# A change to a kernel

A Trainium2 kernel in raw Bass. Each change is traced through the code before it is run; then its result is given, and at the end why.

## The kernel

This version passes the check below. Parts that the changes do not touch are left out, as marked.

~~~python
import concourse.bass as bass
from concourse import mybir
from contextlib import ExitStack
F32 = mybir.dt.float32
BF16 = mybir.dt.bfloat16
ALU = mybir.AluOpType
ACT = mybir.ActivationFunctionType
AX = mybir.AxisListType
B, DIMS, L, D = 8, 4, 750, 64
TOK = B * L
ROUNDS = 8
HALF = L // 2
CH = 125
NC = TOK // CH
BC = L // CH
NH = 8
HP = NH // 2
NE, HID = 8, 256
# ... lines 19 to 22 left out
FULL = L // TILE
LASTN = L - FULL * TILE
LROWS = -(-LASTN // QUADS)
NT = FULL + 1
# ... lines 27 to 29 left out
VC = D + 1
VCH = 120
EC = 500
def reversed_half(buf, b):
    a = buf[64:128, b, L - 1:L]
    return bass.AP(a.tensor, a.offset, [list(a.ap[0]), [-HALF, 2], [-1, HALF]])
def on_scalar(i, j):
    return j < SCALAR_SHARE[i % len(SCALAR_SHARE)]
def keep_warm(pe, bank, idle, count):
    for _ in range(count):
        pe.matmul(bank[:, 0:HALF], idle[:, 0, 0:128], idle[:, 1, 0:HALF], start=True, stop=True)
def build(nc, A, out):
    scratch_qk = nc.dram_tensor("scratch_qk", (B * HP, 128, 3 * L), F32, kind="Internal").ap()
    scratch_ks = nc.dram_tensor("scratch_ks", (NH * 3, TOK), BF16, kind="Internal").ap()
    scratch_v = nc.dram_tensor("scratch_v", (TOK, 2 * NH * D), F32, kind="Internal").ap()
    whole = ExitStack()
    with whole:
        def sbuf(ctx, name, shape, dt=F32):
            return ctx.enter_context(nc.sbuf_tensor(name, shape, dt))
        def psum(ctx, name, shape):
            return ctx.enter_context(nc.psum_tensor(name, shape, F32))
        def semaphore(ctx, name):
            return ctx.enter_context(nc.semaphore(name))
        hx = sbuf(whole, "hx", [CH, NC, D])
        of_acc = sbuf(whole, "of_acc", [CH, BC + NC, D])
        ob_acc = sbuf(whole, "ob_acc", [128, 1 + B, HALF])
# ... lines 56 to 59 left out
        phase_tokens(nc, A, sbuf, psum, semaphore, hx, of_acc, ob_acc, ident, window, select, vinit,
                     scratch_qk, scratch_ks, scratch_v)
        phase_attend(nc, sbuf, psum, semaphore, of_acc, ob_acc, ident, window, select, vinit,
                     scratch_qk, scratch_ks, scratch_v)
        phase_feed(nc, A, out, sbuf, psum, semaphore, hx, of_acc, ob_acc, ident)
def layernorm(nc, vec, link, src, mean, var, cen, sq, var_ready, std_ready, level):
# ... lines 66 to 68 left out
    link(vec.tensor_tensor(cen, src, mean[:, :].unsqueeze(2).to_broadcast([n, c, D]), ALU.subtract))
# ... lines 70 to 74 left out
def phase_tokens(nc, A, sbuf, psum, semaphore, hx, of_acc, ob_acc, ident, window, select, vinit,
                 scratch_qk, scratch_ks, scratch_v):
    with ExitStack() as ctx:
# ... lines 78 to 83 left out
        with ExitStack() as inner:
            x10 = sbuf(inner, "x10", [10, B, L])
            x7 = sbuf(inner, "x7", [7, TOK])
            state = sbuf(inner, "state", [128, B, L + 2])
            last = sbuf(inner, "last", [128, B, L + 2])
# ... lines 89 to 99 left out
            with nc.Block() as block:
                @block.sync
                def _(sp):
                    sp.dma_start(x10[:, :, :], A["x10"].rearrange("k (b l) -> k b l", b=B)).then_inc(loaded, 16)
                    sp.dma_start(w1b[:, :], A["w1b"]).then_inc(loaded, 16)
                    sp.dma_start(w2b[:, :], A["w2b"]).then_inc(loaded, 16)
                    sp.dma_start(w4d[:, :], A["w4d"]).then_inc(loaded, 16)
                    sp.dma_start(w3b[:, :], A["w3b"]).then_inc(loaded, 16)
                    sp.dma_start(x7[:, :], A["x7"]).then_inc(loaded, 16)
                    sp.dma_start(ident[:, :], A["ident"]).then_inc(loaded, 16)
                    sp.dma_start(window[:, :], A["window"]).then_inc(loaded, 16)
                    sp.dma_start(select32[:, :, :], A["select"].rearrange("r (a p) -> r a p", a=2)).then_inc(loaded, 16)
                    sp.dma_start(vinit[:, :], A["vinit"]).then_inc(loaded, 16)
                    sp.wait_ge(loaded, 16 * NLOAD)
                @block.gpsimd
                def _(pool):
# ... lines 116 to 118 left out
                    pool.memset(last[:, :, L:L + 1], 0.0).then_inc(zeroed, 1)
# ... lines 120 to 122 left out
                def _(pe):
# ... lines 124 to 127 left out
                    def into(b, h):
                        return ps[b % 4][:, h, 0:HALF]
                    for b in range(B):
                        if b >= 4:
                            pe.wait_ge((kept_act, kept_vec)[b % 2], (b - 4) // 2 + 1)
                        for h in range(2):
                            mm = pe.matmul(into(b, h), w1b[:, :], x10[:, b, h * HALF:(h + 1) * HALF],
                                           start=True, stop=True)
                        mm.then_inc(summed, 1)
                    with pe.Fori(1, ROUNDS) as t:
                        for b0 in range(0, B, 4):
                            for b in range(b0, b0 + 4):
                                pe.wait_ge((kept_act, kept_vec)[b % 2], t * 4 + (b // 2 - 1))
                                for h in range(2):
                                    pe.matmul(into(b, h), w1b[:, :], x10[:, b, h * HALF:(h + 1) * HALF],
                                              start=True, stop=False)
                            for b in range(b0, b0 + 4):
                                pe.wait_ge((kept_act, kept_vec)[b % 2], t * 4 - 3 + b // 2)
                                for h in range(2):
                                    mm = pe.matmul(into(b, h), w2b[:, :], state[:, b, h * HALF:(h + 1) * HALF],
                                                   start=False, stop=True)
                                mm.then_inc(summed, 1)
                    pe.wait_ge(kept_act, 4 * ROUNDS)
                    pe.wait_ge(kept_vec, 4 * ROUNDS)
                    for g in range(NC // 8):
                        for k in range(8):
# ... lines 154 to 157 left out
                            mm = pe.matmul(dst, x7[:, CH * c:CH * c + CH], w3b[:, :], start=False, stop=True)
                        mm.then_inc(mixed, 1)
                def two(buf, lo, p0=0, p1=128):
                    return lambda b: buf[p0:p1, b, lo:lo + L].rearrange("p (h c) -> p h c", h=2)
                @block.scalar
                def _(act):
                    act.wait_ge(zeroed, 3)
                    for b in range(0, B, 2):
                        act.wait_ge(summed, b + 1)
                        act.activation(two(state, 1)(b), ps[b % 4][:, :, 0:HALF], ACT.Relu).then_inc(kept_act, 1)
                    with act.Fori(1, ROUNDS - 1) as t:
                        for b in range(0, B, 2):
                            act.wait_ge(summed, t * B + b + 1)
                            act.activation(two(state, 1)(b), ps[b % 4][:, :, 0:HALF], ACT.Relu).then_inc(kept_act, 1)
                    for b in range(0, B, 2):
                        act.wait_ge(summed, (ROUNDS - 1) * B + b + 1)
                        act.activation(two(last, 2, 0, 64)(b), ps[b % 4][0:64, :, 0:HALF], ACT.Relu)
                        act.activation(reversed_half(last, b), ps[b % 4][64:128, :, 0:HALF],
# ... lines 176 to 181 left out
                def _(vec):
                    vec.wait_ge(zeroed, 3)
                    vec.wait_ge(loaded, 16 * NLOAD)
                    vec.tensor_copy(select[:, :, :], select32[:, :, :])
                    for b in range(1, B, 2):
                        vec.wait_ge(summed, b + 1)
                        vec.tensor_scalar(two(state, 1)(b), ps[b % 4][:, :, 0:HALF], 0.0, None, ALU.max).then_inc(kept_vec, 1)
                    with vec.Fori(1, ROUNDS - 1) as t:
                        for b in range(1, B, 2):
                            vec.wait_ge(summed, t * B + b + 1)
                            vec.tensor_scalar(two(state, 1)(b), ps[b % 4][:, :, 0:HALF], 0.0, None,
                                              ALU.max).then_inc(kept_vec, 1)
                    for b in range(1, B, 2):
                        vec.wait_ge(summed, (ROUNDS - 1) * B + b + 1)
                        vec.tensor_scalar(two(last, 2, 0, 64)(b), ps[b % 4][0:64, :, 0:HALF], 0.0, None, ALU.max)
                        vec.tensor_scalar(reversed_half(last, b), ps[b % 4][64:128, :, 0:HALF], 0.0, None,
                                          ALU.max).then_inc(kept_vec, 1)
                    for g in range(1, NC // 8, 2):
                        vec.wait_ge(mixed, g + 1)
                        vec.tensor_scalar(h1[:, 8 * g:8 * g + 8, :],
                                          ps[g // 2][0:CH, 1, :].rearrange("p (k d) -> p k d", k=8),
                                          0.0, None, ALU.max).then_inc(mixed_vec, 1)
        with ExitStack() as inner:
            mean = sbuf(inner, "mean", [CH, NC])
            var = sbuf(inner, "var", [CH, NC])
# ... lines 207 to 222 stand in the diff
            pv = [psum(inner, f"pv{k}", [128, 512]) for k in range(2)]
            weights = semaphore(inner, "weights")
            chain = semaphore(inner, "chain_b")
            var_ready = semaphore(inner, "var_ready")
            std_ready = semaphore(inner, "std_ready")
            norm_ready = semaphore(inner, "norm_ready")
            twice_ready = semaphore(inner, "twice_ready")
            turned = semaphore(inner, "turned")
            xt_act = semaphore(inner, "xt_act")
            xt_vec = semaphore(inner, "xt_vec")
            ks_sum = semaphore(inner, "ks_sum")
            ks_kept = semaphore(inner, "ks_kept")
            part_act = semaphore(inner, "part_act")
            part_vec = semaphore(inner, "part_vec")
            q_sum = semaphore(inner, "q_sum")
# ... lines 238 to 244 stand in the diff
            v_made = semaphore(inner, "v_made")
            v_stored = [semaphore(inner, f"v_stored{k}") for k in range(2)]
            ks_stored = [semaphore(inner, f"ks_stored{k}") for k in range(3)]
            NV = TOK // VCH
            QCRED = 2 * HP + 2
            KS_AT = (4, 12)
# ... lines 251 to 258 stand in the diff
                    sp.dma_start(wkt[:, :], A["wkt"]).then_inc(weights, 16)
                    parts = scratch_ks.rearrange("(h k) t -> h k t", k=3)
                    with sp.Fori(0, B) as b:
                        for p in range(HP):
                            n = b * HP + p
                            sp.wait_ge(k_made, n + 1)
                            sp.wait_ge(nq_made, n + 1)
                            sp.sem_inc(turn_b, 1)
                            sp.dma_start(scratch_qk[bass.ds(n, 1), :, :].rearrange("o p c -> (o p) c"),
# ... lines 268 to 274 stand in the diff
                            sp.dma_start(parts[:, k, :], kparts[:, k % 2, :]).then_inc(ks_stored[k], 16)
                    for k in range(2):
                        sp.wait_ge(qk_stored[k], 8 * B * HP + 16)
                        sp.wait_ge(v_stored[k], 8 * NV)
                    for k in range(3):
# ... lines 280 to 286 stand in the diff
                    for g in range(NC // 4):
                        if g >= 2:
                            pe.wait_ge((xt_act, xt_vec)[g % 2], g // 2)
                        for k in range(4):
                            tr = pe.transpose(pt[g % 2][:, k * CH:(k + 1) * CH],
                                              twice[:, 4 * g + k, :, :].rearrange("p a d -> p (a d)"), ident[0:CH, 0:CH])
                        tr.then_inc(turned, 1)
# ... lines 294 to 329 stand in the diff
                    act.sem_inc(qk_stored[0], 16)
                    act.sem_inc(qk_stored[1], 16)
                    act.wait_ge(var_ready, 1)
                    act.activation(var[:, :], var[:, :], ACT.Sqrt).then_inc(std_ready, 1)
                    act.wait_ge(norm_ready, 1)
                    act.copy(twice[:, :, 1, :], twice[:, :, 0, :]).then_inc(twice_ready, 1)
# ... lines 336 to 341 stand in the diff
                            act.mul(qk[p % 2][:, 2, :], qk[p % 2][:, 1, :], -0.5).then_inc(nq_made, 1)
                    act.wait_ge(ks_kept, 2 * B)
                    act.copy(kparts[:, 0, :], ks32[:, :]).then_inc(part_act, 1)
                    act.wait_ge(part_vec, 1)
                    act.copy(kparts[:, 1, :], ks32[:, :]).then_inc(part_act, 1)
                    act.wait_ge(part_vec, 2)
                    act.wait_ge(ks_stored[0], 16)
                    act.copy(kparts[:, 0, :], ks32[:, :]).then_inc(part_act, 1)
                @block.vector
                def _(vec):
                    links = [0]
                    def link(ins):
                        links[0] += 1
                        ins.then_inc(chain, 1)
                        vec.wait_ge(chain, links[0])
                    layernorm(nc, vec, link, h1[:, :, :], mean, var, cen[:, :, :], twice[:, :, 1, :], var_ready, std_ready, 1)
                    link(vec.tensor_tensor(twice[:, :, 0, :], cen[:, :, :],
                                           var[:, :].unsqueeze(2).to_broadcast([CH, NC, D]), ALU.mult))
                    vec.tensor_tensor(hx[:, :, :], h1[:, :, :], twice[:, :, 0, :], ALU.add).then_inc(norm_ready, 1)
# ... lines 361 to 370 stand in the diff
                            vec.wait_ge(qk_stored[p % 2], b * (8 * HP) + (p // 2 + 1) * 16)
                            vec.tensor_scalar(qk[p % 2][:, 0, :], xt[:, bass.ds(b * L, L)], wkc[:, p:p + 1], None,
                                              ALU.mult).then_inc(k_made, 1)
                            vec.wait_ge(q_sum, n + 1)
# ... lines 375 to 386 stand in the diff
                            vec.wait_ge(part_act, k + 1)
                            vec.tensor_tensor(ks32[:, :], ks32[:, :], kparts[:, k, :], ALU.subtract).then_inc(part_vec, 1)
def phase_attend(nc, sbuf, psum, semaphore, of_acc, ob_acc, ident, window, select, vinit,
                 scratch_qk, scratch_ks, scratch_v):
    with ExitStack() as ctx:
        ring = sbuf(ctx, "ring", [128, RING, QUADS, L])
        qk = [sbuf(ctx, f"qk{k}", [128, 3, L]) for k in range(2)]
        ksum = [sbuf(ctx, f"ksum{k}", [6, L], BF16) for k in range(2)]
        vb = [sbuf(ctx, f"vb{k}", [CH, BC, 2, D]) for k in range(2)]
        vbs = sbuf(ctx, "vbs", [CH, BC, 2, D])
        ex = [sbuf(ctx, f"ex{k}", [128, L]) for k in range(2)]
        ext = sbuf(ctx, "ext", [CH, BC, 2, L + 2])
        vf = [sbuf(ctx, f"vf{k}", [128, 2, VC]) for k in range(3)]
        zero = sbuf(ctx, "zero", [6, 512], BF16)
        rz = sbuf(ctx, "rz", [CH, BC, 2])
        part = sbuf(ctx, "part", [CH, BC, 2, D])
        sc = [psum(ctx, f"sc{k}", [128, 2, 512]) for k in range(2)]
        pv = psum(ctx, "pvf", [128, 2, 512])
        ob = psum(ctx, "ob", [128, 512])
        tr = psum(ctx, "tr", [128, 512])
        vset = semaphore(ctx, "vset")
        turn_c = semaphore(ctx, "turn_c")
        qk_in = [semaphore(ctx, f"qk_in{k}") for k in range(2)]
        vf_in = [semaphore(ctx, f"vf_in{k}") for k in range(3)]
        vf_used = semaphore(ctx, "vf_used")
# ... lines 412 to 423 left out
        def pairs(eng, body):
            with eng.Fori(0, B) as b:
                with eng.Fori(0, HP // 2) as g:
                    for par in range(2):
                        body(b * HP + g * 2 + par, b, g * 2 + par, par, b * (HP // 2) + g, b + (1 if par else g))
        def tiles(eng, n, body):
            body(n * NT + 1, 0, 0, n * STEPS, 0, "first")
            with eng.Fori(0, (FULL - 1) // 2) as u:
# ... lines 432 to 438 left out
        with nc.Block() as block:
            @block.sync
            def _(sp):
                sp.wait_ge(vset, 2)
                def tile(T, t, s0, G, par, kind, b, hp):
                    k = 2 if kind == "last" else par
                    sp.wait_ge(vf_used, T + 1)
                    sp.sem_inc(turn_c, 1)
                    rows = LROWS if kind == "last" else TILE
                    for j in range(QUADS if kind == "last" else 1):
                        cnt = min(rows, LASTN - rows * j) if kind == "last" else TILE
                        for h in range(2):
                            p0 = 32 * j + h
                            sp.dma_start(vf[k][p0:p0 + 2 * cnt - 1:2, h, 0:D],
                                         scratch_v[bass.ds(b * L + s0 + rows * j, cnt),
                                                   bass.ds(hp * 2 * D + h * D, D)]).then_inc(vf_in[k], 16)
                pairs(sp, lambda n, b, hp, par, m, back: tiles(sp, n, lambda *a: tile(*a, b, hp)))
            @block.gpsimd
            def _(pool):
                def load(n, b, hp, par, m, back):
                    pool.wait_ge(ob_made, n + 2)
                    pool.dma_start(qk[par][:, :, :].rearrange("p k l -> p (k l)"),
                                   scratch_qk[bass.ds(n, 1), :, :].rearrange("o p c -> (o p) c")).then_inc(qk_in[par], 16)
                    pool.dma_start(ksum[par][:, :],
                                   scratch_ks[bass.ds(hp * 6, 6), bass.ds(b * L, L)]).then_inc(qk_in[par], 16)
                    pool.dma_start(vb[par][:, :, :, :].rearrange("p c k d -> p c (k d)"),
                                   scratch_v[bass.ds(b * L, L), bass.ds(hp * 2 * D + NH * D, 2 * D)]
# ... lines 466 to 468 left out
            def _(pe):
                pe.wait_ge(vset, 2)
                def after(T, par, k, loads):
                    pe.wait_ge(ex_made, T + 1)
                    pe.wait_ge(vf_in[k], loads)
                    for c in range(BC):
                        mm = pe.matmul(pv[0:CH, c // 3, (c % 3) * 2 * VC:(c % 3 + 1) * 2 * VC],
# ... lines 476 to 478 left out
                    mm.then_inc(vf_used, 1)
                def turn(T, par, r):
                    pe.wait_ge(tr_kept, T * 2 + r + 1)
# ... lines 482 to 485 left out
                def backward(c, n):
# ... lines 487 to 490 left out
                    for k in range(2):
                        for h in range(2):
                            mm = pe.matmul(ob[64 * h:64 * h + 64, 0:HALF], vbs[:, c, k, :],
                                           ext[:, c, k, h * HALF:(h + 1) * HALF],
                                           start=(c + k == 0), stop=(c == BC - 1 and k == 1))
                    if c == BC - 1:
                        mm.then_inc(ob_made, 1)
                def tile(T, G, par, kind, npar, before, behind):
                    bank = sc[par]
                    for h in range(2):
                        pe.matmul(bank[:, h, 0:HALF], select[:, int(kind == "last"), :],
                                  ksum[npar][:, h * HALF:(h + 1) * HALF],
                                  start=True, stop=False, skip_group_check=True)
                    steps = members(kind)
                    for i, js in enumerate(steps):
                        pe.wait_ge(made_vec, G + i + 1)
                        pe.wait_ge(made_act, G + i + 1)
                        for h in range(2):
                            for j, s in js:
                                mm = pe.matmul(bank[32 * j:32 * j + 32, h, 0:HALF], window[:, 30 - 2 * i:62 - 2 * i],
                                               ring[:, i % RING, j, h * HALF:(h + 1) * HALF],
                                               start=False, stop=(i == len(steps) - 1 or (j, s + 1) == (QUADS - 1, LASTN)),
                                               skip_group_check=True)
                        mm.then_inc(ring_free, 1)
# ... lines 515 to 520 left out
                def open_sums():
                    for g in range(2):
                        pe.matmul(pv[0:CH, g, 0:3 * 2 * VC], zero[:, 0:CH], zero[:, 0:3 * 2 * VC],
                                  start=True, stop=False, skip_group_check=True)
                def pair(n, b, hp, npar, m, back):
# ... lines 526 to 530 left out
                    with pe.Fori(0, (FULL - 1) // 2) as u:
                        for r in range(2):
                            T = n * NT + (u * 2 + (2 + r))
                            tile(T, n * STEPS + u * (2 * ROWS) + (1 + r) * ROWS, 1 - r, "inner", npar,
                                 (T - 1, r, r, (n * (6 - r) + u + 1) * 32), None)
                    T = n * NT + FULL + 1
                    tile(T, n * STEPS + FULL * ROWS, FULL % 2, "last", npar, (T - 1, 0, 0, (n * 6 + 6) * 32), None)
                open_sums()
                for h in range(2):
                    mm = pe.matmul(sc[FULL % 2][:, h, 0:HALF], zero[:, 0:128], zero[:, 0:HALF], start=True, stop=True)
                mm.then_inc(ring_free, RING)
                pairs(pe, pair)
                N = B * HP
# ... lines 544 to 548 left out
            def keep_half(copy, r, s0, kind):
                src = tr[0:CH, 0:384].rearrange("p (c m k) -> p c m k", c=3, k=2)
                if kind == "last":
                    for k in range(2):
                        for c in range(3):
                            dst = ext[:, 3 * r + c, k, FULL * TILE:FULL * TILE + QUADS * LROWS]
                            x = copy(dst.rearrange("p (j i) -> p j i", j=QUADS),
                                     src[:, c, :, k].rearrange("p (j i) -> p j i", j=QUADS)[:, :, 0:LROWS])
                    return x
                for k in range(2):
                    x = copy(ext[:, 3 * r:3 * r + 3, k, bass.ds(s0, TILE)], src[:, :, :, k])
                return x
            @block.scalar
            def _(act):
# ... lines 563 to 567 left out
                def finish(par):
                    act.activation(ex[par][:, :].rearrange("p (h c) -> p h c", h=2), sc[par][:, :, 0:HALF],
                                   ACT.Exp, scale=-2.0 / D ** 0.5).then_inc(ex_made, 1)
                def keep(T, s0, kind):
                    act.wait_ge(tr_made, T * 2 + 2)
                    keep_half(act.copy, 1, s0, kind).then_inc(tr_kept, 1)
                def tile(T, s0, G, par, kind, npar, before):
                    rows = members(kind)
                    for i, js in enumerate(rows):
                        act.wait_ge(ring_free, G + i + 1)
                        for j, s in js:
                            if on_scalar(i, j):
                                x = act.activation(ring[:, i % RING, j, :], qk[npar][:, 0, :], ACT.Abs,
                                                   bias=qk[npar][:, 2, bass.ds(s0 + s, 1)], scale=0.5)
# ... lines 582 to 586 left out
                def pair(n, b, hp, npar, m, back):
                    act.wait_ge(qk_in[npar], (m + 1) * 48)
                    tile(n * NT + 1, 0, n * STEPS, 0, "first", npar, (n * NT, FULL * TILE, "last"))
                    with act.Fori(0, (FULL - 1) // 2) as u:
                        for r in range(2):
                            t = u * 2 + (1 + r)
                            T = n * NT + t + 1
                            tile(T, t * TILE, n * STEPS + t * ROWS, 1 - r, "inner", npar,
                                 (T - 1, (t - 1) * TILE, "inner"))
                    T = n * NT + FULL + 1
                    tile(T, FULL * TILE, n * STEPS + FULL * ROWS, FULL % 2, "last", npar,
                         (T - 1, (FULL - 1) * TILE, "inner"))
                pairs(act, pair)
                N = B * HP
# ... lines 601 to 604 left out
            def _(vec):
# ... lines 606 to 616 left out
                def keep(T, s0, kind):
                    vec.wait_ge(tr_made, T * 2 + 1)
# ... lines 619 to 622 left out
                def weigh(n, npar):
                    vec.wait_ge(vf_used, n * NT + 3)
                    for g in range(2):
                        sums = pv[0:CH, g, 0:3 * 2 * VC].rearrange("p (c k v) -> p c k v", c=3, k=2)
# ... lines 627 to 633 left out
                def forward(n, back):
                    for g in range(2):
                        for k in range(2):
                            sums = pv[0:CH, g, 0:3 * 2 * VC].rearrange("p (c k v) -> p c k v", c=3, k=2)
# ... lines 638 to 641 left out
                    mine = of_acc[:, bass.ds(back * BC, BC), :]
                    link(vec.tensor_tensor(mine, mine, part[:, :, 0, :], ALU.add), n * LINKS + 3)
                    link(vec.tensor_tensor(mine, mine, part[:, :, 1, :], ALU.add), n * LINKS + 4)
                def backward(n, back):
                    vec.wait_ge(ob_made, n + 3)
                    vec.wait_ge(ob_free, n + 1)
                    mine = ob_acc[:, bass.ds(back, 1), :].rearrange("p o c -> p (o c)")
                    vec.tensor_tensor(mine, mine, ob[:, 0:HALF], ALU.add).then_inc(ob_free, 1)
                def tile(s0, G, kind, npar, before, behind):
                    for i, js in enumerate(members(kind)):
                        vec.wait_ge(ring_free, G + i + 1)
                        for j, s in js:
                            if not on_scalar(i, j):
                                x = vec.tensor_scalar(ring[:, i % RING, j, :], qk[npar][:, 0, :],
                                                      qk[npar][:, 1, bass.ds(s0 + s, 1)],
                                                      qk[npar][:, 2, bass.ds(s0 + s, 1)], ALU.max, ALU.add)
# ... lines 658 to 664 left out
                def pair(n, b, hp, npar, m, back):
                    vec.wait_ge(qk_in[npar], (m + 1) * 48)
                    tile(0, n * STEPS, "first", npar, (n * NT, FULL * TILE, "last"), (n, back))
                    with vec.Fori(0, (FULL - 1) // 2) as u:
                        for r in range(2):
                            t = u * 2 + (1 + r)
                            tile(t * TILE, n * STEPS + t * ROWS, "inner", npar,
                                 (n * NT + t, (t - 1) * TILE, "inner"), None)
# ... lines 673 to 676 left out
                N = B * HP
# ... lines 678 to 681 left out
def phase_feed(nc, A, out, sbuf, psum, semaphore, hx, of_acc, ob_acc, ident):
    with ExitStack() as ctx:
        x2t = sbuf(ctx, "x2t", [128, TOK])
# ... lines 685 to 701 left out
        weights = semaphore(ctx, "weights_d")
# ... lines 703 to 705 left out
        with ExitStack() as inner:
# ... lines 707 to 709 left out
            twice = sbuf(inner, "twice_d", [CH, NC, 2, D])
            gt = sbuf(inner, "gt", [D, TOK])
# ... lines 712 to 731 left out
            xt_act = semaphore(inner, "xt_act_d")
            xt_vec = semaphore(inner, "xt_vec_d")
            gate_sum = semaphore(inner, "gate_sum")
            with nc.Block() as block:
                @block.sync
                def _(sp):
                    sp.dma_start(fant[:, :], A["fant"]).then_inc(weights, 16)
                    sp.dma_start(fb[:, :], A["fb"].partition_broadcast(CH)).then_inc(weights, 16)
                    sp.dma_start(wgt[:, :], A["wgt"]).then_inc(weights, 16)
                    sp.dma_start(bg[:, :], A["bg"].partition_broadcast(CH)).then_inc(weights, 16)
                    sp.dma_start(tri[:, :, :].rearrange("p a b -> p (a b)"),
                                 A["tri"].partition_broadcast(CH)).then_inc(weights, 16)
                    sp.dma_start(w1t[:, :, :].rearrange("p e m -> p (e m)"), A["w1t"]).then_inc(weights, 16)
                    sp.dma_start(b1c[:, :], A["b1c"]).then_inc(weights, 16)
                    sp.dma_start(w2t[:, :, :, :].rearrange("p e h d -> p (e h d)"), A["w2t"]).then_inc(weights, 16)
                    sp.dma_start(b2[:, :, :].rearrange("p e d -> p (e d)"),
                                 A["b2"].partition_broadcast(CH)).then_inc(weights, 16)
                    sp.wait_ge(weights, 16 * NW)
                @block.gpsimd
                def _(pool):
                    pool.wait_ge(weights, 16 * NW)
                    pool.tensor_copy(w1p[0][:, :, :], w1t[:, :, :]).then_inc(w1_split, 1)
                    pool.wait_ge(w1_split, 1)
                    pool.tensor_tensor(w1t[:, :, :], w1t[:, :, :], w1p[0][:, :, :], ALU.subtract).then_inc(w1_split, 1)
# ... lines 756 to 760 left out
                    pool.tensor_tensor(w1p[2][0:64, :, :], w1t[0:64, :, :], w1p[1][0:64, :, :],
                                       ALU.subtract).then_inc(w1_split, 1)
                @block.tensor
                def _(pe):
                    for g in range(B):
                        h = g // (B // 2)
                        for k in range(2 * 3):
                            b, q = 2 * (g % (B // 2)) + k // 3, k % 3
                            mm = pe.transpose((pa + [pg])[g][0:CH, D * k:D * k + D],
                                              ob_acc[64 * h:64 * h + 64, 1 + b, q * CH:(q + 1) * CH],
                                              ident[64 * h:64 * h + 64, 64 * h:64 * h + 64])
                        mm.then_inc(back_t, 1)
# ... lines 773 to 775 left out
                    for g in range(NC // 4):
                        if g >= 2:
                            pe.wait_ge((gt_act, gt_vec)[g % 2], g // 2)
                        for k in range(4):
                            mm = pe.transpose(pa[g % 2][0:D, k * CH:(k + 1) * CH], sg[:, 4 * g + k, :], ident[0:CH, 0:CH])
                        mm.then_inc(g_turned, 1)
                    pe.wait_ge(weights, 16 * NW)
                    pe.wait_ge(gt_act, NC // 8)
                    pe.wait_ge(gt_vec, NC // 8)
                    for g in range(NC // 8):
                        for k in range(8):
                            c = 8 * g + k
                            mm = pe.matmul(pa[g][0:CH, D * k:D * k + D], gt[:, c * CH:(c + 1) * CH], fant[:, :],
                                           start=True, stop=True)
                        mm.then_inc(y_sum, 1)
# ... lines 791 to 793 left out
                    for g in range(NC // 4):
                        if g >= 2:
                            pe.wait_ge((xt_act, xt_vec)[g % 2], g // 2)
                        for k in range(4):
                            mm = pe.transpose(pa[g % 2][:, k * CH:(k + 1) * CH],
                                              twice[:, 4 * g + k, :, :].rearrange("p a d -> p (a d)"), ident[0:CH, 0:CH])
                        mm.then_inc(turned, 1)
                    pe.wait_ge(xt_act, NC // 8)
                    pe.wait_ge(xt_vec, NC // 8)
                    for c in range(NC):
                        mm = pe.matmul(pg[0:CH, NE * c:NE * c + NE], x2t[0:D, c * CH:(c + 1) * CH], wgt[:, :],
                                       start=True, stop=True)
                    mm.then_inc(gate_sum, 1)
                @block.scalar
                def _(act):
                    act.wait_ge(o_made, 1)
                    act.activation(sg[:, :, :], o[:, :, :], ACT.Sigmoid, scale=1.702).then_inc(sg_made, 1)
                    for g in range(0, NC // 4, 2):
                        act.wait_ge(g_turned, g + 1)
                        act.copy(gt[:, 4 * CH * g:4 * CH * (g + 1)], pa[0][0:D, 0:4 * CH]).then_inc(gt_act, 1)
# ... lines 814 to 816 left out
                    act.copy(twice[:, :, 1, :], twice[:, :, 0, :]).then_inc(twice_ready, 1)
                    for g in range(0, NC // 4, 2):
                        act.wait_ge(turned, g + 1)
                        act.copy(x2t[:, 4 * CH * g:4 * CH * (g + 1)], pa[0][:, 0:4 * CH]).then_inc(xt_act, 1)
                @block.vector
                def _(vec):
# ... lines 823 to 841 left out
                    vec.wait_ge(weights, 16 * NW)
# ... lines 843 to 850 left out
                    vec.tensor_tensor(twice[:, :, 0, :], cen[:, :, :],
                                      var[:, :].unsqueeze(2).to_broadcast([CH, NC, D]), ALU.mult).then_inc(norm_ready, 1)
                    for g in range(1, NC // 4, 2):
                        vec.wait_ge(turned, g + 1)
                        vec.tensor_copy(x2t[:, 4 * CH * g:4 * CH * (g + 1)], pa[1][:, 0:4 * CH]).then_inc(xt_vec, 1)
# ... lines 856 to 858 left out
        with ExitStack() as inner:
            xc = sbuf(inner, "xc", [128, EC])
            x12 = [sbuf(inner, f"x12_{r}", [128, EC], BF16) for r in range(2)]
            x13 = [sbuf(inner, f"x13_{r}", [128, EC], BF16) for r in range(2)]
# ... lines 863 to 872 left out
            relu_act = semaphore(inner, "relu_act")
# ... lines 874 to 882 left out
            NQ = TOK // EC
# ... lines 884 to 886 left out
            with nc.Block() as block:
                @block.sync
                def _(sp):
                    with sp.Fori(0, NQ // 2) as it:
                        for r in range(2):
# ... lines 892 to 894 left out
                            sp.dma_start(view[bass.ds(q * EC, EC), :].rearrange("(c p) d -> p c d", p=CH),
# ... lines 896 to 899 left out
                def _(pool):
                    with pool.Fori(0, NQ // 2) as it:
                        for r in range(2):
# ... lines 903 to 910 left out
                            link(pool.tensor_copy(xc[:, :], x2t[:, bass.ds(q * EC, EC)]))
                            link(pool.tensor_copy(x12[r][:, :], xc[:, :]))
                            link(pool.tensor_tensor(xc[:, :], xc[:, :], x12[r][:, :], ALU.subtract))
                            link(pool.tensor_copy(x13[r][0:64, :], x12[r][0:64, :]))
                            link(pool.tensor_copy(x12[r][64:128, :], xc[64:128, :]))
                            link(pool.tensor_tensor(x13[r][64:128, :], xc[64:128, :], x12[r][64:128, :], ALU.subtract))
                @block.tensor
                def _(pe):
                    def ups(q, r):
                        pe.wait_ge(xc_split, q * XS + XS)
                        for e in range(NE):
                            pe.wait_ge(relu_act, q * (2 * NE) + (2 * e + 2))
                            for h in range(2):
                                for k, x in enumerate((x12[r], x12[r], x13[r])):
                                    mm = pe.matmul(pu[(2 * e + h) % 4][:, 0:EC], w1p[k][:, 2 * e + h, :], x[:, :],
                                                   start=(k == 0), stop=(k == 2))
                                mm.then_inc(up, 1)
                    def downs(q, r):
                        pe.wait_ge(relu_act, q * (2 * NE) + (2 * NE + 4))
                        for s in range(SUB):
                            pe.wait_ge(y_free, q * SUB + (s + 1))
                            for e in range(NE):
                                for h in range(2):
                                    mm = pe.matmul(py[s][0:CH, e * D:(e + 1) * D],
                                                   hid[r][2 * e + h][:, s * CH:(s + 1) * CH], w2t[:, e, h, :],
                                                   start=(h == 0), stop=(h == 1))
                            mm.then_inc(down, 1)
                    pe.wait_ge(w1_split, 5)
                    with pe.Fori(0, NQ // 2) as it:
# ... lines 940 to 943 left out
                def _(act):
# ... lines 945 to 951 left out
                    with act.Fori(0, NQ // 2) as it:
                        for r in range(2):
                            q = it * 2 + r
                            act.wait_ge(y_free, q * SUB + 1)
                            for k in range(2 * NE):
                                act.wait_ge(up, q * (2 * NE) + (k + 1 + 4 * NE))
                                act.activation(hid[r][k][:, :], pu[k % 4][:, 0:EC], ACT.Relu,
                                               bias=b1c[:, k:k + 1]).then_inc(relu_act, 1)
                @block.vector
                def _(vec):
# ... lines 962 to 968 left out
                    vec.tensor_tensor(gex[:, :, :], gs[:, :, :], gmax[:, :].unsqueeze(2).to_broadcast([CH, NC, NE]),
                                      ALU.subtract).then_inc(shifted, 1)
                    for half in range(2):
                        cs = slice(half * NC // 2, (half + 1) * NC // 2)
# ... lines 973 to 994 left out
                    with vec.Fori(0, NQ // 2) as it:
                        for r in range(2):
# ... lines 997 to 1003 left out
                            for s in range(SUB):
# ... lines 1005 to 1010 left out
                                link(vec.tensor_tensor(w[:, :, :], w[:, :, :],
                                                       comb[:, bass.ds(q * SUB + s, 1), :].rearrange("p o e -> p (o e)")
                                                       .unsqueeze(2).to_broadcast([CH, NE, D]), ALU.mult))
                                link(vec.reduce_sum(red[s % 2][:, :], w[:, :, :].rearrange("p e d -> p d e"), axis=AX.X))
                                x = vec.tensor_tensor(res[r][:, s, :], red[s % 2][:, :],
                                                      h2[:, bass.ds(q * SUB + s, 1), :].rearrange("p o d -> p (o d)"), ALU.add)
                                if s == SUB - 1:
                                    x.then_inc(res_made, 1)
def arrange(inputs):
    import numpy as np
    g = {k: np.asarray(v) for k, v in inputs.items()}
    f = np.float32
    xf = g["x"].transpose(1, 0, 2).reshape(DIMS, TOK)
    xr = g["x"][:, :, ::-1].transpose(1, 0, 2).reshape(DIMS, TOK)
    ones = np.ones((3, TOK), f)
    z4, z64 = np.zeros((DIMS, D), f), np.zeros((D, D), f)
    w1, w2, w3, w4 = (g[f"L0_tok_W{k}"].T for k in (1, 2, 3, 4))
    b1, b2, b3, b4 = (g[f"L0_tok_b{k}"][None, :] for k in (1, 2, 3, 4))
    w, bias, wk = g["L0_attn_wqv_w"], g["L0_attn_wqv_b"], g["L0_attn_wk"]
    window = np.zeros((128, 62), f)
    window[0:64, 30] = 1.0
    window[64:128, 31] = 1.0
    select = np.zeros((6, 2, 128), f)
    vinit = np.zeros((128, 2, 2), f)
    for p in range(128):
        j, i, k = p // 32, (p % 32) // 2, p % 2
        for last in range(2):
            if not last or (i < LROWS and LROWS * j + i < LASTN):
                vinit[p, last, k] = 1.0
                if not on_scalar(i, j):
                    select[3 * k:3 * k + 3, last, p] = -0.5
    tri = np.zeros((NE, NE), f)
    for e in range(NE):
        tri[e, :e] = 1.0
    W1, W2 = g["L0_ffn_W1"], g["L0_ffn_W2"]
    return {
        "x10": np.concatenate([xf, xr, ones[0:2]]), "x7": np.concatenate([xf, ones]),
        "w1b": np.concatenate([np.concatenate([w1, z4], 1), np.concatenate([z4, w1], 1),
                               np.concatenate([b1, b1], 1), np.concatenate([b2, b2], 1)]),
# ... lines 1050 to 1056 stand in the diff
        "w1t": np.concatenate([W1.transpose(2, 0, 1).reshape(D, NE * HID)] * 2),
        "b1c": g["L0_ffn_b1"].reshape(2 * NE, 128).T,
        "w2t": W2.reshape(NE, D, 2, 128).transpose(3, 0, 2, 1).reshape(128, NE * 2 * D),
        "b2": g["L0_ffn_b2"].reshape(-1),
    }
def kernel(**inputs):
    import numpy as np
    import concourse.bacc as _bacc
    from concourse.bass_utils import run_bass_kernel_spmd as _run
    nc = _bacc.Bacc("TRN2", target_bir_lowering=False, num_devices=1)
    arrays, aps = {}, {}
    for name, a in arrange(inputs).items():
        a = np.ascontiguousarray(a)
        arrays[f"in_{name}"] = a
        aps[name] = nc.dram_tensor(f"in_{name}", a.shape, F32, kind="ExternalInput").ap()
    out = nc.dram_tensor("out_h", (B, L, D), F32, kind="ExternalOutput").ap()
    build(nc, aps, out)
    r = _run(nc, [arrays], core_ids=[0])
    return r.results[0]["out_h"]
~~~

## The check

Each version is built for the chip and then run in the instruction-level simulator with its race detector on. The run must end, and the outputs must be finite and agree with the reference within bounds. A version can fail by a data race, a semaphore race, a deadlock, NaN or inf, wrong values, a read of memory that it has not written, or a refusal by the build. The simulator fills memory that was never written with NaN and refuses most reads of bytes that still belong to an earlier tile. The race detector takes semaphore waits and drains, with what follows from them, as order. Queue order serves between TensorE's matmuls and transposes, except in the row-tile case below; on another engine it does not order a compute instruction's write after an earlier compute instruction's read, whatever the distance. It also counts as data races, when nothing orders them, two engines on one PSUM bank and 32-partition quadrant, reads included; two matmuls from different row tiles of one tiling mode into one bank and quadrant; and two Pool instructions in which different Q7 cores both read or both write the same 16 partitions, the cores being counted from each operand's start partition. A wait on an engine's compute instruction covers its earlier compute instructions. Most reads of SBUF or PSUM bytes last written under another tensor's name are refused, padding included.

## Change 1, to the kernel above

~~~diff
--- before.py
+++ after.py
@@ -207,16 +207,18 @@
             cen = sbuf(inner, "cen", [CH, NC, D])
             twice = sbuf(inner, "twice", [CH, NC, 2, D])
             xt = sbuf(inner, "xt", [128, TOK])
-            wq = sbuf(inner, "wq", [D, NH * D])
-            wv = sbuf(inner, "wv", [D, 2 * NH * D])
+            w32 = sbuf(inner, "w32", [128, 3 * NH * D])
+            wp = [sbuf(inner, f"wp{k}", [128, 3 * NH * D], BF16) for k in range(3)]
+            x12 = sbuf(inner, "x12_b", [128, TOK], BF16)
+            x13 = sbuf(inner, "x13_b", [128, TOK], BF16)
             bq = sbuf(inner, "bq", [128, HP])
             bv = sbuf(inner, "bv", [128, 2 * NH * D])
             wkc = sbuf(inner, "wkc", [128, HP])
             wkt = sbuf(inner, "wkt", [D, NH])
             qk = [sbuf(inner, f"qk_out{k}", [128, 3, L]) for k in range(2)]
-            vs = [sbuf(inner, f"vs{k}", [VCH, 2 * NH * D]) for k in range(2)]
-            xb = [sbuf(inner, f"xb{k}", [D, L]) for k in range(2)]
-            ks32 = sbuf(inner, "ks32", [NH, TOK])
+            ks32 = twice[0:NH, :, :, :].rearrange("p c a d -> p (c a d)")[:, 0:TOK]
+            vs = [sbuf(inner, f"vs{k}", [128, 2 * NH * D]) for k in range(2)]
+            left = [vs[k][:, 0:L] for k in range(2)]
             kparts = sbuf(inner, "kparts", [NH, 2, TOK], BF16)
             pt = [psum(inner, f"pt{k}", [128, 512]) for k in range(2)]
             pq = [psum(inner, f"pq{k}", [128, 2, 512]) for k in range(2)]
@@ -238,7 +240,11 @@
             q_made = semaphore(inner, "q_made")
             nq_made = semaphore(inner, "nq_made")
             k_made = semaphore(inner, "k_made")
-            xb_made = semaphore(inner, "xb_made")
+            w_split = semaphore(inner, "w_split")
+            x_first = semaphore(inner, "x_first")
+            x_left = semaphore(inner, "x_left")
+            x_second = semaphore(inner, "x_second")
+            x_split = semaphore(inner, "x_split")
             turn_b = semaphore(inner, "turn_b")
             qk_stored = [semaphore(inner, f"qk_stored{k}") for k in range(2)]
             v_sum = semaphore(inner, "v_sum")
@@ -251,8 +257,7 @@
             with nc.Block() as block:
                 @block.sync
                 def _(sp):
-                    sp.dma_start(wq[:, :], A["wq"]).then_inc(weights, 16)
-                    sp.dma_start(wv[:, :], A["wv"]).then_inc(weights, 16)
+                    sp.dma_start(w32[:, :], A["wqv"]).then_inc(weights, 16)
                     sp.dma_start(bq[:, :], A["bq"]).then_inc(weights, 16)
                     sp.dma_start(bv[:, :], A["bv"].partition_broadcast(128)).then_inc(weights, 16)
                     sp.dma_start(wkc[:, :], A["wkc"]).then_inc(weights, 16)
@@ -268,7 +273,7 @@
                                          qk[p % 2][:, :, :].rearrange("p k l -> p (k l)")).then_inc(qk_stored[p % 2], 16)
                     for c in range(NV):
                         sp.wait_ge(v_made, 2 * c + 2)
-                        sp.dma_start(scratch_v[c * VCH:(c + 1) * VCH, :], vs[c % 2][:, :]).then_inc(v_stored[c % 2], 16)
+                        sp.dma_start(scratch_v[c * VCH:(c + 1) * VCH, :], vs[c % 2][0:VCH, :]).then_inc(v_stored[c % 2], 16)
                         if c % 10 == 9 and c // 10 < 3:
                             k = c // 10
                             sp.wait_ge(part_act, k + 1)
@@ -280,7 +285,7 @@
                         sp.wait_ge(ks_stored[k], 16)
                 @block.tensor
                 def _(pe):
-                    pe.wait_ge(weights, 16 * 6)
+                    pe.wait_ge(weights, 16 * 5)
                     pe.wait_ge(var_ready, 1)
                     keep_warm(pe, pv[0], ob_acc, 14)
                     pe.wait_ge(twice_ready, 1)
@@ -294,36 +299,44 @@
                     keep_warm(pe, pv[0], ob_acc, 4)
                     pe.wait_ge(xt_act, NC // 8)
                     pe.wait_ge(xt_vec, NC // 8)
+                    pe.wait_ge(w_split, 5)
+                    with pe.Fori(0, B // 2) as g:
+                        for r in range(2):
+                            pe.wait_ge(x_split, g * 2 + (r + 1))
+                            for p in range(HP):
+                                n = g * (2 * HP) + (r * HP + p)
+                                pe.wait_ge(q_made, n + QCRED - 1)
+                                for h in range(2):
+                                    for k, x in enumerate((x12, x12, x13)):
+                                        mm = pe.matmul(pq[p % 2][:, h, 0:HALF], wp[k][:, p * 128:(p + 1) * 128],
+                                                       x[:, bass.ds(g * (2 * L) + (r * L + h * HALF), HALF)],
+                                                       start=(k == 0), stop=(k == 2))
+                                mm.then_inc(q_sum, 1)
                     for k in range(2 * B):
                         if k >= 2:
                             pe.wait_ge(ks_kept, k - 1)
                         pe.matmul(pt[k % 2][0:NH, 0:HALF], wkt[:, :], xt[0:D, k * HALF:(k + 1) * HALF],
                                   start=True, stop=True).then_inc(ks_sum, 1)
-                    with pe.Fori(0, B // 2) as g:
-                        for r in range(2):
-                            pe.wait_ge(xb_made, g * 2 + (r + 1))
-                            for p in range(HP):
-                                n = g * (2 * HP) + (r * HP + p)
-                                pe.wait_ge(q_made, n + QCRED - 1)
-                                for h in range(2):
-                                    mm = pe.matmul(pq[p % 2][:, h, 0:HALF], wq[:, p * 128:(p + 1) * 128],
-                                                   xb[r][:, h * HALF:(h + 1) * HALF], start=True, stop=True)
-                                mm.then_inc(q_sum, 1)
                     for c in range(NV):
                         for h in range(2):
                             if c:
                                 pe.wait_ge(v_made, 2 * c - 1 + h)
-                            pe.matmul(pv[h][0:VCH, :], xt[0:D, c * VCH:(c + 1) * VCH], wv[:, h * 512:(h + 1) * 512],
-                                      start=True, stop=True).then_inc(v_sum, 1)
+                            for k, x in enumerate((x12, x12, x13)):
+                                mm = pe.matmul(pv[h][0:VCH, :], x[:, c * VCH:(c + 1) * VCH],
+                                               wp[k][:, (1 + h) * 512:(2 + h) * 512], start=(k == 0), stop=(k == 2))
+                            mm.then_inc(v_sum, 1)
                 @block.gpsimd
                 def _(pool):
-                    pool.wait_ge(weights, 16 * 6)
-                    pool.wait_ge(xt_act, NC // 8)
-                    pool.wait_ge(xt_vec, NC // 8)
-                    with pool.Fori(0, B // 2) as g:
-                        for r in range(2):
-                            pool.wait_ge(q_made, g * (2 * HP) + (r * HP + QCRED - HP))
-                            pool.tensor_copy(xb[r][:, :], xt[0:D, bass.ds(g * (2 * L) + r * L, L)]).then_inc(xb_made, 1)
+                    pool.wait_ge(weights, 16 * 5)
+                    pool.tensor_copy(wp[0][:, :], w32[:, :]).then_inc(w_split, 1)
+                    pool.wait_ge(w_split, 1)
+                    pool.tensor_tensor(w32[:, :], w32[:, :], wp[0][:, :], ALU.subtract).then_inc(w_split, 1)
+                    pool.wait_ge(w_split, 2)
+                    pool.tensor_copy(wp[2][64:128, :], wp[0][64:128, :]).then_inc(w_split, 1)
+                    pool.wait_ge(w_split, 3)
+                    pool.tensor_copy(wp[1][:, :], w32[:, :]).then_inc(w_split, 1)
+                    pool.wait_ge(w_split, 4)
+                    pool.tensor_tensor(wp[2][0:64, :], w32[0:64, :], wp[1][0:64, :], ALU.subtract).then_inc(w_split, 1)
                 @block.scalar
                 def _(act):
                     act.sem_inc(q_made, QCRED)
@@ -336,6 +349,18 @@
                     for g in range(0, NC // 4, 2):
                         act.wait_ge(turned, g + 1)
                         act.copy(xt[:, 4 * CH * g:4 * CH * (g + 1)], pt[0][:, 0:4 * CH]).then_inc(xt_act, 1)
+                    act.wait_ge(xt_act, NC // 8)
+                    act.wait_ge(xt_vec, NC // 8)
+                    for b in range(2):
+                        act.copy(x12[:, b * L:(b + 1) * L], xt[:, b * L:(b + 1) * L]).then_inc(x_first, 1)
+                    for b in range(B):
+                        cols = slice(b * L, (b + 1) * L)
+                        act.wait_ge(x_left, b + 1)
+                        act.copy(x12[64:128, cols], left[b % 2][64:128, :])
+                        act.copy(x13[0:64, cols], x12[0:64, cols]).then_inc(x_second, 1)
+                        if b + 2 < B:
+                            cols = slice((b + 2) * L, (b + 3) * L)
+                            act.copy(x12[:, cols], xt[:, cols]).then_inc(x_first, 1)
                     with act.Fori(0, B) as b:
                         for p in range(HP):
                             act.wait_ge(q_made, b * HP + (p + 1 + QCRED))
@@ -361,10 +386,19 @@
                     for g in range(1, NC // 4, 2):
                         vec.wait_ge(turned, g + 1)
                         vec.tensor_copy(xt[:, 4 * CH * g:4 * CH * (g + 1)], pt[1][:, 0:4 * CH]).then_inc(xt_vec, 1)
-                    for k in range(2 * B):
-                        vec.wait_ge(ks_sum, k + 1)
-                        vec.tensor_copy(ks32[:, k * HALF:(k + 1) * HALF], pt[k % 2][0:NH, 0:HALF]).then_inc(ks_kept, 1)
-                    vec.wait_ge(weights, 16 * 6)
+                    def third(b):
+                        cols = slice(b * L, (b + 1) * L)
+                        vec.wait_ge(x_second, b + 1)
+                        vec.tensor_tensor(x13[64:128, cols], left[b % 2][64:128, :], x12[64:128, cols],
+                                          ALU.subtract).then_inc(x_split, 1)
+                    for b in range(B):
+                        cols = slice(b * L, (b + 1) * L)
+                        vec.wait_ge(x_first, b + 1)
+                        vec.tensor_tensor(left[b % 2], xt[:, cols], x12[:, cols], ALU.subtract).then_inc(x_left, 1)
+                        if b >= 1:
+                            third(b - 1)
+                    third(B - 1)
+                    vec.wait_ge(weights, 16 * 5)
                     with vec.Fori(0, B) as b:
                         for p in range(HP):
                             n = b * HP + p
@@ -375,12 +409,15 @@
                             vec.tensor_scalar(qk[p % 2][:, 1, :].rearrange("p (h c) -> p h c", h=2),
                                               pq[p % 2][:, :, 0:HALF], bq[:, p:p + 1], None,
                                               ALU.add).then_inc(q_made, 1)
+                    for k in range(2 * B):
+                        vec.wait_ge(ks_sum, k + 1)
+                        vec.tensor_copy(ks32[:, k * HALF:(k + 1) * HALF], pt[k % 2][0:NH, 0:HALF]).then_inc(ks_kept, 1)
                     for c in range(NV):
                         if c >= 2:
                             vec.wait_ge(v_stored[c % 2], 16 * (c // 2))
                         for h in range(2):
                             vec.wait_ge(v_sum, 2 * c + h + 1)
-                            vec.tensor_tensor(vs[c % 2][:, h * 512:(h + 1) * 512], pv[h][0:VCH, :],
+                            vec.tensor_tensor(vs[c % 2][0:VCH, h * 512:(h + 1) * 512], pv[h][0:VCH, :],
                                               bv[0:VCH, h * 512:(h + 1) * 512], ALU.add).then_inc(v_made, 1)
                         if c in KS_AT:
                             k = KS_AT.index(c)
@@ -1050,7 +1087,7 @@
         "w2b": np.concatenate([np.concatenate([w2, z64], 1), np.concatenate([z64, w2], 1)]),
         "w4d": np.concatenate([w4, w4]), "w3b": np.concatenate([w3, b3, b4, b4]),
         "ident": np.eye(128, dtype=f), "window": window, "select": select.reshape(6, 256), "vinit": vinit.reshape(128, 4),
-        "wq": w[0:NH * D].T, "wv": w[NH * D:].T, "bq": bias[0:NH * D].reshape(HP, 128).T, "bv": bias[NH * D:],
+        "wqv": np.concatenate([w.T, w.T]), "bq": bias[0:NH * D].reshape(HP, 128).T, "bv": bias[NH * D:],
         "wkc": wk.reshape(HP, 128).T, "wkt": wk.T,
         "fant": g["L0_attn_fanin_w"].T, "fb": g["L0_attn_fanin_b"],
         "wgt": g["L0_ffn_Wg"].T, "bg": g["L0_ffn_bg"], "tri": tri.reshape(-1),
~~~

### Trace

1. Hunks in order.
 - SBUF: `wq`, `wv`, `xb` and the own `ks32` go. `w32` (f32), `wp[0..2]`, `x12` and `x13` (BF16) come in. `ks32` becomes a view of `twice`. `vs` grows to 128 partitions, and `left[k]` is a view of `vs[k]`.
 - Semaphores: `xb_made` goes; `w_split`, `x_first`, `x_left`, `x_second`, `x_split` come in.
 - sync: one `w32` load replaces two, and the store of `vs` takes rows 0:VCH.
 - tensor: the weights wait is 16*5, a `w_split` wait is added, Q and V use three matmuls each, and the ks matmuls move after Q.
 - gpsimd: the weight split replaces the `xb` copies.
 - scalar: `x12` and `x13` copies.
 - vector: `left` and `third`; the ks copies move after Q; `vs` rows are cut.
 - host: `wqv` stacked twice.

2. Space. Per partition in bytes: `hx` 12288, `of_acc` 13824, `ob_acc` 13500, making 39612. `ident` 512, `window` 248, `select` 512 and `vinit` 16 give 40900. `h1` 12288 gives 53188, `cen` 65476, `twice` 24576 gives 90052, `xt` 24000 gives 114052. `w32` 6144 gives 120196, `wp` 9216 gives 129412, `x12` and `x13` 24000 give 153412. `bv` 157508, `qk` 18000 gives 175508, `vs` 8192 gives 183700, `kparts` 24000 gives 207700, and the small ones about 448 give 208148. The Trainium skill's SBUF page gives about 208 KiB usable, 212992. The margin is about 4,700 bytes, before any tensor of the left-out lines that is not counted above. The declarations in the omitted lines 56 to 59 and 78 to 83 are not visible, and some dtypes above are inferred. The growth is only +3216 bytes (9216 + 24000 - 6000 - 24000), so nothing printed overflows.

3. Weights count. Loads: `w32`, `bq`, `bv`, `wkc`, `wkt`, five in all. The waits say `16 * 5`. They agree.

4. Arithmetic. `wp[0]` = w1 on all rows, `w32` becomes the residual, `wp[2][64:128]` = w1, `wp[1]` = w2, and `wp[2][0:64]` = w3. `x12` holds x1 above x2, `x13` holds x1 above x3. The three matmuls give (x1+x2)w1, (x1+x2)w2, and x1w3+x3w1. That is the intended six-plus-one term product. `wqv` columns 0:512 are q, and `(1 + h) * 512` reaches 512:1024 and 1024:1536, the old `wv`. Values are right if the data is ordered.

5. Pool chain. Each instruction increments `w_split`, and the next waits for 1, 2, 3, 4. The operands starting at partition 64 use different Q7 cores by the check's count, but the waits order them. PE waits for 5. This closes at `pool.wait_ge(w_split, 4)`.

6. Scalar against vector on `x12`. First trip: ACT copies x12 for b=0 and b=1, `x_first` = 2. Vector writes `left[0]`, `x_left` = 1. ACT then overwrites `x12[64:128]` after `act.wait_ge(x_left, b + 1)`, so the vector read of `x12` is done. The `x13[0:64]` copy reads x12 rows whose ACT write was covered by x_first through x_left. `x_second` on that copy covers the preceding one. `third(b)` waits for `x_second` b+1. All RAW pairs here are ordered.

7. Deadlock in that ring? Vector order: left0, left1, third0, left2, third1, and so on. `left2` needs x_first 3, made by ACT after x_left 1. `third0` needs x_second 1, also after x_left 1. Last trip: left7 needs x_first 8, made in ACT's b=5 after x_left 6; third7 needs x_second 8 after x_left 8. No cycle.

8. Is the reuse of `left[b % 2]` ordered? There are two readers of `left[0]` for b=0: ACT's `act.copy(x12[64:128, cols], left[b % 2][64:128, :])`, and the vector's own `third(0)`. The writer is vector's left2, `vec.tensor_tensor(left[b % 2], xt[:, cols], x12[:, cols], ALU.subtract)`. ACT's read precedes x_first 3 in ACT's queue, and left2 waits `x_first` 3, so that reader is covered.

9. The vector reader: `third(0)` is issued after left1 and directly before left2's wait. It increments `x_split`, and the only wait on `x_split` is in the tensor engine. Does `x_first` 3 imply third(0) is done? ACT raises it after waiting for x_left 1, that is left0, and third(0) comes later than left0. x_left 2 belongs to left1, which also precedes third(0). So no wait met before left2 covers third(0).

10. The check says queue order on engines other than TensorE does not order a write after an earlier read, whatever the distance. The Trainium skill's VectorE page likewise says the DRAIN is not a data-visibility fence. Left2 writes all 128 partitions of `vs[0][:, 0:750]`, while third(0) reads partitions 64:128 of the same bytes. The same holds for b=5: left5 writes `left[1]` and third(3), just before it, reads it; x_first 6 follows only x_left 4, that is left3. It holds again for b=7 with third(5). Six such pairs are unordered.

11. Compare the care printed elsewhere on this engine: `vec.wait_ge(ob_free, n + 1)` before the next in-place add, and `link` around `part`, `w` and `red`. Those wait on the vector's own semaphore; the new ring does not.

12. Remaining places. `ks32` over `twice`: PE transposes read `twice` before the ks matmuls, and vector writes after `ks_sum`, so that is ordered; 6000 of 6144 columns are used. `vs` in the V phase comes after `v_sum`, behind PE's final x_split 8, so third(7) is covered. PSUM `pt` is rewritten after the `xt_act` and `xt_vec` waits. ACT reaches `ks_kept` only after its Q loop, and vector makes ks after its Q loop, so there is no cycle. `third`'s two inputs both start at partition 64, in one quadrant.

13. Forecast: no build fault, deadlock or value fault is found in the printed lines. The unordered read by `third(b - 2)` against the write of `left[b % 2]` on the vector engine exists on every schedule, and a race detector working by semaphores reports it. A data race is expected first.

Verdict before the run: it fails with a data race (chance of passing: 10 in 100).

### Result

The version failed with a data race.

~~~text
RaceCondition: Single-core race (core 0)
WRITE(vs0) without proper synchronization with prior op READ(vs0) which is DVE instruction #58, but this WRITE is only synchronized with DVE instructions through #56.
Prior Instruction I-1330 : DVE TensorTensor wait:S[x_second]>=1 out=[dt.bfloat16@x13_b_set+384000:[[6000, 64], [1, 750]]] in=[dt.float32@vs0_set+65536:[[1024, 64], [1, 750]], dt.bfloat16@x12_b_set+384000:[[6000, 64], [1, 750]]] op=AluOpType.subtract  update:S[x_split]++1
Current Instruction I-1332 : DVE TensorTensor wait:S[x_first]>=3 out=[dt.float32@vs0_set:[[1024, 128], [1, 750]]] in=[dt.float32@xt_set+1500:[[6000, 128], [1, 750]], dt.bfloat16@x12_b_set+1500:[[6000, 128], [1, 750]]] op=AluOpType.subtract  update:S[x_left]++1
~~~

## Trying a fix

Steps 8 to 10 found it. I-1330 is `third(0)`, DVE #58, reading `vs0` from partition 64; I-1332 is left2, writing all 128 partitions. Its `x_first` 3 reaches back to left0 only, DVE #56, so the read is uncovered.

~~~diff
--- before.py
+++ after.py
@@ -395,4 +395,6 @@
                         cols = slice(b * L, (b + 1) * L)
                         vec.wait_ge(x_first, b + 1)
+                        if b >= 2:
+                            vec.wait_ge(x_split, b - 1)
                         vec.tensor_tensor(left[b % 2], xt[:, cols], x12[:, cols], ALU.subtract).then_inc(x_left, 1)
                         if b >= 1:
~~~

Before left b the engine has issued `third(0)` to `third(b - 2)`, which raise `x_split` to b - 1. The new wait for b = 2 to 7 asks for 1 to 6, so all six reuses are ordered and none waits on later work. No memory or semaphore is added. The main risk is a fault hidden behind the first one, in the left-out lines or in the moved ks stage; the printed orders there hold. Chance of passing: 88 in 100.

The patched version passed the check.

The run bears out the forecast: with the wait on `x_split` the version passes, and no second fault showed behind the first. It was not run on a chip. The patch cures the fault, since the wait names the read that was open, and b = 2 to 7 covers all six reuses. By the model given under "On a chip" below, that order already held on a chip, so there the wait only states it; what it removes is the fault that the check reports. No printed line shows another place to mend.

## Why change 1 failed

The deciding rule is the check's: queue order on VectorE does not order a write after an earlier read. Before the change these lines had no `left`. The slots of `xb` were read by the tensor engine, and Pool waited on `q_made` before it rewrote one. The slots of `vs` were rewritten after a wait on `v_stored`.

On a chip, the VectorE page's model holds an instruction whose SBUF input starts in another quadrant than the last reader's first input. `third` starts at 64 and left 2 at 0, so left 2 starts only after `third` finishes. Only the checker objects, by that model, which no vendor document describes (not run).

The trace in hindsight. Step 9 decided it, and step 10's six pairs recount correctly for b = 2 to 7; the message reports the first of them. Step 4 is false at "six-plus-one term product": the three matmuls give x1w1, x2w1, x1w2, x2w2, x1w3 and x3w1, which is six. Step 2's sums recount to 208148, a margin of about 4,700 and a growth of 3216, but rest on inferred dtypes and left-out declarations. The patched version, with the same buffers, settles the doubts over space, the arithmetic and the absence of a deadlock.

To carry over. When a non-TensorE engine rewrites bytes that it has itself read, trace the waits before each rewrite back to the increments they prove, and check that these, or a drain, cover the engine's own last read of the bytes.
